# A change to a kernel

A Trainium2 kernel in raw Bass. Each change is traced through the code before it is run; then its result is given, and at the end why.

## The inputs

From the reference program:

~~~python
kernel_name = 'mk_seq_preln_d1_jaxref_r4_102af7'
~~~

The reference program's inputs, by name, type and shape:

~~~text
L0_attn_x: float32 [8, 512, 256]
L0_attn_qkv_w: float32 [768, 256]
L0_attn_out_w: float32 [256, 256]
L0_ffn_w1_w: float32 [1024, 256]
L0_ffn_w1_s: float32 [1024]
L0_ffn_w2_w: float32 [1024, 256]
L0_ffn_w2_s: float32 [1024]
L0_ffn_h1_w: float32 [1024, 1024]
L0_ffn_h1_s: float32 [1024]
L0_ffn_h2_w: float32 [1024, 1024]
L0_ffn_h2_s: float32 [1024]
L0_ffn_w3_w: float32 [256, 1024]
L0_ffn_w3_s: float32 [256]
~~~

## The kernel

This version passes the check below. Parts that the changes do not touch are left out, as marked.

~~~python
import concourse.bass as bass
from concourse import mybir
from contextlib import ExitStack
F32 = mybir.dt.float32
F32R = mybir.dt.float32r
U16 = mybir.dt.uint16
I32 = mybir.dt.int32
ALU = mybir.AluOpType
ACT = mybir.ActivationFunctionType
AX = mybir.AxisListType
P = 128
NB, SEQ, EMB = 8, 512, 256
HEADS, HD = 16, 16
HID = 1024
NT = SEQ // P
NF = EMB // P
NH = HID // P
HPT = P // HD
NGLOB = 4
SCALE = HD ** -0.5
LN_EPS = 1e-5
FAR_OFF = 3.0e38
UH = 4
UNITS = NT * HEADS // UH
GROUPS = HEADS // UH
LATER = UNITS - GROUPS
FAR = UNITS - 2 * GROUPS
KEYS = 2 * P
COLS = KEYS + NGLOB
SM_RING = 3
STAT_RING = 4
PARTS = 4
PAIRS = HEADS // 2
SPLIT_SCALE = (-SCALE, 1.0)
Q_PARTS, K_PARTS = (0, 0, 1, 1), (2, 3, 2, 3)
SAVES = PARTS
T_LAG, PV_LAG = 2, 3
HALVES = 2 * UNITS
GATED = NH
DEEP = 2 * NH
HALF = SEQ // 2
STEPS = UNITS + NT
SLOTS, SLOT = NH, HID
H1_AT, H2_AT, DN_AT, UP_AT = 0, NH, 2 * NH, 2 * NH + 2
CHUNKS = UP_AT + 4
DN_SLOTS, UP_SLOTS = (0, 1), (2, 3, 4, 5)
FIRST = {0: H1_AT, 1: H1_AT + 1, 2: UP_AT, 3: UP_AT + 1, 4: UP_AT + 2, 5: UP_AT + 3, 6: H1_AT + 6, 7: H1_AT + 7}
OTHERS = [n for n in range(CHUNKS) if n not in FIRST.values()]
EARLY = 6
CHECKS = (SLOTS + EARLY) // 2
DOWN_BANKS = (2, 3, 0, 1)
GATED_BANKS = ((2, 3), (0, 1))
GELU_TILES = ((0, 4), (4, 6), (6, 7), (7, 8))
BEFORE = ("t0", "t1", "gs", "vg")
ROUND = ("t0", "t1", "qk0", "qk1", "qk2", "qk3", "o0", "gs", "o1", "pg0", "o2", "n0", "pg1", "n1", "n2", "o3",
         "vg", "n3")
LN1_STEPS, QK_STEP, GS_STEP = (1, 2), 3, 8
def wait(engine, semaphore, value):
    if value > 0:
        engine.wait_ge(semaphore, value)
def layer_kernel(nc, x, qkvT, outT, ffn_w, ffn_s, s3row, rope, mask, small, out):
    x_v = x.rearrange("b (t p) e -> b p t e", p=P)
    out_v = out.rearrange("b (t p) e -> b t p e", p=P)
    qk_scratch = [[nc.dram_tensor(f"qk_scratch{c % 2}{f}", (2, PAIRS // NF, P, SEQ), F32, kind="Internal").ap()
                   for f in range(NF)] for c in range(2)]
    w_scratch = nc.dram_tensor("w_scratch", (P, CHUNKS * SLOT), F32, kind="Internal").ap()
    W_UP, W_H1 = 0, 2 * NF * HID
    W_H2 = W_H1 + NH * HID
    W_DN = W_H2 + NH * HID
    def chunk_of_weights(n):
        if n < DN_AT:
            layer, m = divmod(n, NH)
            at = (W_H1, W_H2)[layer]
            return ffn_w[:, at:at + NH * HID].rearrange("p (k o) -> p k o", o=HID)[:, :, m * P:(m + 1) * P]
        if n < UP_AT:
            at = W_DN + (n - DN_AT) * SLOT
            return ffn_w[:, at:at + SLOT].rearrange("p (k o) -> p k o", o=P)
        m = 2 * (n - UP_AT)
        return ffn_w[:, W_UP:W_H1].rearrange("p (u o) -> p u o", o=HID)[:, :, m * P:(m + 2) * P]
    ctx = ExitStack()
    with ctx:
        def sem(name):
            return ctx.enter_context(nc.semaphore(name))
        base = (nc.sbuf_base + 31) // 32 * 32
        arena_bytes = (nc.sbuf_usable_end - base) // 32 * 32 - 64
        ctx.enter_context(nc.sbuf_tensor("arena", [P, arena_bytes // 4], F32))
        used = [base]
        def sb(name, shape, dt=F32, at=None):
            size = 4
            for n in shape[1:]:
                size *= n
            if at is None:
                at = used[0]
                used[0] = (at + size + 31) // 32 * 32
                assert used[0] <= base + arena_bytes, (name, used[0] - base, arena_bytes)
            return nc.alloc_sbuf_tensor_at(name, shape, dt, offset=at)
        W = sb("W", [P, SLOTS, SLOT], F32R)
# ... lines 98 to 115 left out
        PT = sb("PT", [P, 2, 2, UH, P])
# ... lines 117 to 133 left out
        inv_sum = sb("inv_sum", [P, EMB])
        rinv_wide = sb("rinv_wide", [P, HEADS, HD])
        Vg = sb("Vg", [HEADS * NGLOB, EMB])
        xnG = sb("xnG", [P, NF, HEADS, NGLOB])
        PgT = sb("PgT", [HEADS * NGLOB, P])
        Kg = sb("Kg", [P, NF, HPT, NGLOB])
        Pg = sb("Pg", [P, 2, NF, UH, 2, NGLOB])
        Gs = sb("Gs", [P, 2, HEADS, NGLOB])
        Gs_next = sb("Gs_next", [P, 2, HEADS, NGLOB])
        gmin = sb("gmin", [P, 2, HEADS])
        gmin_next = sb("gmin_next", [P, 2, HEADS])
        smin = sb("smin", [P, STAT_RING, UH])
        rowsum = sb("rowsum", [P, 2, HEADS])
        rinv = sb("rinv", [P, HEADS])
        bn1 = sb("bn1", [P, NT, 6])
        mv1 = sb("mv1", [P, NT, 2])
# ... lines 150 to 164 left out
        consts = sb("consts", [P, small.shape[1]])
        vg_mask = sb("vg_mask", [HEADS * NGLOB, HEADS])
        at = 0
        ident = consts[:, at:at + P]
# ... lines 169 to 172 left out
        at += 1
        assert at + UH * NGLOB + 4 * UH == small.shape[1]
        def unit_scores(n, lo=0, hi=KEYS):
            return Sm[:, n % SM_RING, :, lo:hi]
        bank = [ctx.enter_context(nc.psum_tensor(f"bank{i}", [P, 512], F32)) for i in range(8)]
        MISC = bank[6]
        def qk_bank(b, n):
            return MISC if b else bank[n]
        consts_loaded = sem("consts_loaded")
        qkv_loaded = sem("qkv_loaded")
# ... lines 183 to 222 left out
        v_done = sem("v_done")
        v_kept = sem("v_kept")
# ... lines 225 to 227 left out
        vg_done = sem("vg_done")
        vg_kept = sem("vg_kept")
# ... lines 230 to 242 left out
        glob_kept = sem("glob_kept")
        pv_done = sem("pv_done")
        pv_kept = sem("pv_kept")
        o_done = sem("o_done")
        x1_added = sem("x1_added")
# ... lines 248 to 268 left out
        N_CONST = 4
        def has_a(r):
            return r + 1 < NB
        def has_q(r):
            return r + 2 < NB
        def tile_at(n, lag):
            i, rest = divmod(n - lag, GROUPS)
            return i if rest == 0 and 0 <= i < NT else None
        @block.sync
        def _(sp):
            def save_split(b, f, kind):
                sp.wait_ge(split_done, 2 * NF * b + 2 * f + kind + 1)
                if b >= 2:
                    if kind:
                        sp.wait_ge(k_stacked[f], 16 * (b - 1))
                    else:
                        sp.wait_ge(q_stacked[f], 32 * NT * (b - 1))
                rows = qk_scratch[b % 2][f][kind].rearrange("s (e a d) c -> a s e d c", e=2, a=PARTS)
                for part, source in enumerate((Q_PARTS, K_PARTS)[kind]):
                    sp.dma_start(rows[part].rearrange("s e d c -> (s e) d c"),
                                 split[:, source, :].bitcast(F32)).then_inc(split_saved[f][kind], 16)
            def load_queries(b, t, f):
                if t == 0:
                    sp.wait_ge(split_saved[f][0], 16 * SAVES * (b + 1))
                used = UNITS * b + GROUPS * (t - 1) + GROUPS // NF * (f + 1)
                wait(sp, s_done, 2 * used)
                pairs = slice(f * PAIRS // NF, (f + 1) * PAIRS // NF)
                for half in range(2):
                    rows = slice(half * PARTS * HD, (half + 1) * PARTS * HD)
                    sp.dma_start(Qs[rows, pairs, half, :].bitcast(F32),
                                 qk_scratch[b % 2][f][0].rearrange("s p c -> p s c")[rows, :, t * P:(t + 1) * P])\
                        .then_inc(q_stacked[f], 16)
            def load_keys(b, f):
                sp.wait_ge(split_saved[f][1], 16 * SAVES * (b + 1))
                wait(sp, s_done, HALVES * b)
                sp.dma_start(Ks[:, f * PAIRS // NF:(f + 1) * PAIRS // NF, :].bitcast(F32),
                             qk_scratch[b % 2][f][1].rearrange("s p c -> p s c")).then_inc(k_stacked[f], 16)
            def load_first_stacks(b):
                for f in range(NF):
                    load_queries(b, 0, f)
                    load_keys(b, f)
            def save_weights(n):
                src = chunk_of_weights(n)
                sp.dma_start(w_scratch[:, n * SLOT:(n + 1) * SLOT].rearrange("p (k o) -> p k o", o=src.shape[2]), src)\
                    .then_inc(scratch_written[n], 16)
            def load_weights(n, slot):
                sp.wait_ge(scratch_written[n], 16)
                sp.dma_start(W[:, slot, :].bitcast(F32), w_scratch[:, n * SLOT:(n + 1) * SLOT])\
                    .then_inc(w_loaded[slot], 16)
            def stage_weights(j):
                src = chunk_of_weights(FIRST[j] if j < SLOTS else OTHERS[j - SLOTS])
                dst = stage_a[:, j, :] if j < SLOTS else stage_b[:, j - SLOTS, :]
                sp.dma_start(dst.rearrange("p (k o) -> p k o", o=src.shape[2]), src).then_inc(stage_loaded[j // 2], 16)
            def stage_late(j):
                sp.wait_ge(low_summed, j // 2 + 1)
                sp.wait_ge(w_placed, j + 1)
                src = chunk_of_weights(OTHERS[EARLY + j])
                sp.dma_start(stage_a[:, j, :].rearrange("p (k o) -> p k o", o=src.shape[2]), src)\
                    .then_inc(late_loaded[j], 16)
            def load_x(b):
                wait(sp, rope_done, 2 * NF * b)
                sp.dma_start(x_in[:, :, :], x_v[b]).then_inc(x_loaded, 16)
            def load_x1(b):
                if b:
                    sp.wait_ge(y_copied, 16 * b)
                    sp.wait_ge(xn2_done, NT * b)
                sp.dma_start(x1[:, :, :], x_v[b]).then_inc(x1_loaded, 16)
            def store_y(b):
                for t in range(NT):
                    sp.wait_ge(y_done, NT * b + t + 1)
                    sp.dma_start(out_v[b, t], y_acc[:, t, :]).then_inc(y_stored, 16)
            def copy_x1(b):
                if b:
                    sp.wait_ge(y_stored, 16 * NT * b)
                else:
                    sp.wait_ge(low_summed, CHECKS + 1)
                sp.wait_ge(x1_added, NT * (b + 1))
                sp.dma_start(y_acc[:, :, :], x1[:, :, :]).then_inc(y_copied, 16)
            def beside_attention(r):
                deep = max(r, 0) * DEEP
                for n in range(UNITS):
                    if has_a(r) and n % 2 and n < LATER:
                        load_queries(r + 1, n // GROUPS + 1, n % GROUPS // 2)
                    if r >= 0:
# ... lines 353 to 355 left out
                        elif n - NH in DN_SLOTS:
                            load_weights(DN_AT + n - NH, n - NH)
                        elif r + 1 < NB:
                            if n - NH in UP_SLOTS:
                                load_weights(UP_AT + UP_SLOTS.index(n - NH), n - NH)
# ... lines 361 to 369 left out
                    if has_q(r):
                        if n in (4, 5, 6, 7):
                            save_split(r + 2, (n - 4) // 2, n % 2)
                        if n == 8 and r + 3 < NB:
                            load_x(r + 3)
                if has_q(r):
# ... lines 376 to 395 left out
            for n in OTHERS[4:]:
                save_weights(n)
            for r in range(NB):
                if r:
                    sp.wait_ge(down_done, NT * r)
# ... lines 401 to 403 left out
                copy_x1(r)
                if r + 1 < NB:
                    load_x1(r + 1)
                sp.wait_ge(gated_done, GATED * (r + 1))
                for slot in UP_SLOTS:
                    load_weights(H1_AT + slot, slot)
                beside_attention(r)
            store_y(NB - 1)
            sp.wait_ge(y_stored, 16 * NT * NB)
        @block.tensor
        def _(pe):
            def misc_free(r, name):
                if r == -2:
                    order, n = BEFORE, BEFORE.index(name)
                    before = (r, order[n - 1]) if n else None
                else:
                    order = [u for u in ROUND if has_q(r) or u[0] in "opn"]
                    n = order.index(name)
                    if n:
                        before = (r, order[n - 1])
                    else:
                        before = (r - 1, "n3") if r >= 0 else (-2, "vg")
                if before is None:
                    return
                r, name = before
                a, b, i = r + 1, r + 2, int(name[-1]) if name[-1].isdigit() else 0
                done, count = {
                    "t": (xnT_done, NF * b + i + 1), "q": (rot_done, 2 * NF * b + i + 1), "g": (gs_kept, b + 1),
                    "v": (vg_kept, b + 1), "o": (x1_added, NT * a + i + 1), "p": (glob_kept, 2 * a + i + 1),
                    "n": (x2lo_done, NT * a + i + 1)}[name[0]]
                wait(pe, done, count)
            def ln1_transposes(r, half):
                b = r + 2
                misc_free(r, f"t{half}")
                for t in (2 * half, 2 * half + 1):
                    pe.wait_ge(xn1_done, NT * b + t + 1)
                    for f in range(NF):
                        mm = nc.tensor.transpose(MISC[:, f * 2 * P + t % 2 * P:f * 2 * P + (t % 2 + 1) * P],
                                                 x_in[:, t, f * P:(f + 1) * P], ident)
                mm.then_inc(ln1_turned, 1)
            def qk_projection(r, n):
                b, f, kind = r + 2, n // 2, n % 2
                if b:
                    misc_free(r, f"qk{n}")
                if n == 0:
                    pe.wait_ge(xnT_done, NF * (b + 1))
                col = kind * EMB + f * P
                for kk in range(NF):
                    mm = nc.tensor.matmul(qk_bank(b, n)[:, :], qkv_w[:, kk, col:col + P], xnT[:, kk, :],
                                          start=(kk == 0), stop=(kk == NF - 1))
                mm.then_inc(qk_done, 1)
            def global_scores(r):
                b = r + 2
                misc_free(r, "gs")
                pe.wait_ge(kg_done, b + 1)
                for i in range(2):
                    for f in range(NF):
                        col = (i * NF + f) * HPT * NGLOB
                        mm = nc.tensor.matmul(MISC[:, col:col + HPT * NGLOB], q[:, f, (i + 2) * P:(i + 3) * P],
                                              Kg[:, f, :, :].rearrange("p h j -> p (h j)"), start=True, stop=True)
                mm.then_inc(g_done, 1)
            def v_projection(r):
                b = r + 2
                for t in range(NT):
                    if t < 2:
                        wait(pe, (prev_kept, cur_kept)[t], (LATER, UNITS)[t] * (b - 1))
                    else:
                        pe.wait_ge(v_kept, 2 * NT * b + 2 * (t - 1))
                    for kk in range(NF):
                        mm = nc.tensor.matmul(bank[4 + t % 2][:, 0:EMB], xnT[:, kk, t * P:(t + 1) * P],
                                              qkv_w[:, kk, 2 * EMB:3 * EMB], start=(kk == 0), stop=(kk == NF - 1))
                    mm.then_inc(v_done, 1)
            def values_of_first(r):
                b = r + 2
                misc_free(r, "vg")
                pe.wait_ge(xg_done, b + 1)
                for kk in range(NF):
                    mm = nc.tensor.matmul(MISC[0:HEADS * NGLOB, 0:EMB],
                                          xnG[:, kk, :, :].rearrange("p h j -> p (h j)"),
                                          qkv_w[:, kk, 2 * EMB:3 * EMB], start=(kk == 0), stop=(kk == NF - 1))
                mm.then_inc(vg_done, 1)
            def scores(a, n):
                i, g = n // GROUPS, n % GROUPS
                if g % 2 == 0:
                    pe.wait_ge(q_stacked[g // 2], 32 * (NT * a + i + 1))
                    if i == 0:
                        pe.wait_ge(k_stacked[g // 2], 16 * (a + 1))
                if a == 0 and n == 0:
                    pe.wait_ge(q_zeroed, 2)
                if n:
                    pe.wait_ge(s_free, HALVES * a + 2 * n)
                elif a:
                    pe.wait_ge(mul_done, GATED * a - 1)
                else:
                    pe.wait_ge(rot_done, 2 * NF)
                lo = 0 if i else P
                for half in range(2):
                    for c2 in range(2):
                        pair = g * UH // 2 + c2
                        mm = nc.tensor.matmul(bank[2 + half][:, c2 * KEYS + lo:(c2 + 1) * KEYS],
                                              Qs[:, pair, half, :],
                                              Ks[:, pair, i * P + lo - P:(i + 1) * P], start=True, stop=True)
                    mm.then_inc(s_done, 1)
            def turn_cur(a, n):
                pe.wait_ge(exp_done, UNITS * a + n + 1)
                if n:
                    pe.wait_ge(cur_kept, UNITS * a + n)
                else:
                    pe.wait_ge(v_kept, 2 * NT * (a + 1))
                for c in range(UH):
                    mm = nc.tensor.transpose(bank[5][:, c * P:(c + 1) * P], unit_scores(n, P)[:, c, :], ident)
                mm.then_inc(cur_turned, 1)
            def turn_prev(a, n):
                if n < GROUPS:
                    return
                wait(pe, prev_kept, LATER * a + n - GROUPS)
                for c in range(UH):
                    mm = nc.tensor.transpose(bank[4][:, c * P:(c + 1) * P], Sm[:, n % SM_RING, c, 0:P], ident)
                mm.then_inc(prev_turned, 1)
            def turn_globals(r, i):
                a = r + 1
                misc_free(r, f"pg{i}")
                pe.wait_ge(pg_done, FAR * a + GROUPS * (i + 1))
                nc.tensor.transpose(MISC[0:HEADS * NGLOB, 0:P], Pg[:, i, :, :, :, :].rearrange("p f c u j -> p (f c u j)"),
                                    ident).then_inc(glob_turned, 1)
            def weighted_values(a, n):
                i, g = n // GROUPS, n % GROUPS
                f = g * UH // HPT
                pe.wait_ge(cur_kept, UNITS * a + n + 1)
                if i:
                    pe.wait_ge(prev_kept, LATER * a + n - GROUPS + 1)
                if g == 0:
                    wait(pe, pv_kept, NT * a + i)
                out = bank[7][:, f * P:(f + 1) * P]
                v = (v_even, v_odd)[g % 2]
                for side in ((1, 0) if i else (1,)):
                    for c in range(UH):
                        col = f * P + 32 * c
                        mm = nc.tensor.matmul(out[32 * c:32 * c + 32, :], v[:, i - 1 + side, col:col + 32],
                                              PT[:, n % 2, side, c, :], start=(g == 0 and side == 1),
                                              stop=(g == GROUPS - 1 and side == (0 if i else 1) and i < 2),
                                              skip_group_check=True)
                if g == GROUPS - 1:
                    if i > 1:
                        pe.wait_ge(vg_kept, a + 1)
                        pe.wait_ge(glob_kept, 2 * a + i - 1)
                        for f in range(NF):
                            mm = nc.tensor.matmul(bank[7][:, f * P:(f + 1) * P], Vg[:, f * P:(f + 1) * P], PgT[:, :],
                                                  start=False, stop=(f == NF - 1), skip_group_check=True)
                    pe.wait_ge(rinv_spread, NT * a + i + 1)
                    for f in range(NF):
                        mm = nc.tensor.transpose(
                            bank[7][:, EMB + f * P:EMB + (f + 1) * P],
                            rinv_wide[:, f * HPT:(f + 1) * HPT, :].rearrange("p h d -> p (h d)"), ident)
                mm.then_inc(pv_done, 1)
            def out_projection(r, i):
                a = r + 1
                misc_free(r, f"o{i}")
                pe.wait_ge(pv_kept, NT * a + i + 1)
                for f in range(NF):
                    mm = nc.tensor.matmul(MISC[:, 0:EMB], featT[:, f, i * P:(i + 1) * P], out_w[:, f, :],
                                          start=(f == 0), stop=(f == NF - 1))
                mm.then_inc(o_done, 1)
            def ln2_transposes(r, i):
                a = r + 1
                misc_free(r, f"n{i}")
                pe.wait_ge(xn2_done, NT * a + i + 1)
                for f in range(NF):
                    mm = nc.tensor.transpose(MISC[:, f * P:(f + 1) * P], xn2[:, i, f * P:(f + 1) * P], ident)
                mm.then_inc(ln2_turned, 1)
            def gated_tile(r, m, general):
                if m < 2:
# ... lines 576 to 589 left out
                for u in range(2):
                    for kk in range(NF):
                        col = ((u * NF + kk) * 2 + m % 2) * P
                        lhsT = W[:, slot, col:col + P]
                        for part, h in enumerate((x2_hi, x2_lo)):
                            rhs = h[:, kk, :]
                            if general:
                                rhs = rhs.bitcast(F32)
                            mm = nc.tensor.matmul(bank[GATED_BANKS[m % 2][u]][:, :],
                                                  lhsT.bitcast(F32) if general else lhsT, rhs,
                                                  start=(kk == 0 and part == 0), stop=(kk == NF - 1 and part == 1))
                mm.then_inc(gated_done, 1)
            def deep_quarter(r, n, quarter, general):
                layer, m = n // NH, n % NH
                h_hi, h_lo = ((a_hi, a_lo), (b_hi, b_lo))[layer]
                if quarter == 0:
# ... lines 606 to 611 left out
                    if m in DN_SLOTS:
                        wait(pe, w_loaded[m], 16 * (3 * r + layer))
                    elif m in UP_SLOTS:
                        pe.wait_ge(w_loaded[m], 16 * (3 * r + 1 + layer))
                    else:
                        wait(pe, w_loaded[m], 16 * (2 * r + layer))
                for kk in (2 * quarter, 2 * quarter + 1):
                    if n == 0:
# ... lines 620 to 623 left out
                    for part, h in enumerate((h_hi, h_lo)):
                        rhs = h[:, kk, :]
                        if general:
                            rhs = rhs.bitcast(F32)
                        mm = nc.tensor.matmul(bank[n % 2][:, :], lhsT.bitcast(F32) if general else lhsT, rhs,
                                              start=(kk == 0 and part == 0), stop=(kk == NH - 1 and part == 1))
                if quarter == 3:
                    mm.then_inc(deep_done, 1)
            def down_tile(r, t, general):
                if t < 2:
# ... lines 634 to 642 left out
                for kk in range(NH):
# ... lines 644 to 646 left out
                    for part, h in enumerate((a_hi, a_lo)):
                        lhsT = h[:, kk, t * P:(t + 1) * P]
                        if general:
                            lhsT = lhsT.bitcast(F32)
                        mm = nc.tensor.matmul(bank[DOWN_BANKS[t]][:, 0:EMB], lhsT,
                                              rhs.bitcast(F32) if general else rhs,
                                              start=(kk == 0 and part == 0), stop=(kk == NH - 1 and part == 1))
                mm.then_inc(down_done, 1)
            def step(r, n, general):
                a, with_a, with_q, with_f = r + 1, has_a(r), has_q(r), r >= 0
                t, u = n - T_LAG, n - PV_LAG
                if with_a and n < UNITS:
# ... lines 659 to 677 left out
                if with_f and n >= DEEP:
                    down_tile(r, n - DEEP, general)
                if with_q and n in LN1_STEPS:
                    ln1_transposes(r, n - LN1_STEPS[0])
                if with_q and 0 <= n - QK_STEP < 2 * NF:
                    qk_projection(r, n - QK_STEP)
                if with_q and n == GS_STEP:
# ... lines 685 to 692 left out
            def beside_attention(r, general):
                for n in range(STEPS):
                    step(r, n, general)
                if has_q(r):
                    v_projection(r)
                    values_of_first(r)
# ... lines 699 to 713 left out
            def rounds(general):
                for r in range(NB):
                    ln2_transposes(r - 1, NT - 1)
                    for m in range(NH):
                        gated_tile(r, m, general)
                    beside_attention(r, general)
# ... lines 720 to 724 left out
        def _(act):
            def keep_xnT(r, half):
                act.wait_ge(ln1_turned, NF * (r + 2) + half + 1)
                nc.scalar.copy(xnT[:, :, half * HALF:(half + 1) * HALF],
                               MISC[:, :].rearrange("p (f q) -> p f q", f=NF)).then_inc(xnT_done, 1)
            def split_hi(r, n):
                b, f, kind = r + 2, n // 2, n % 2
                act.wait_ge(rope_done, 2 * NF * b + n + 1)
                wait(act, split_saved[1 - f][kind], 16 * SAVES * (b + f))
                nc.scalar.activation(split[:, 2 * kind, :], (q, k)[kind][:, f, :], ACT.Copy,
                                     scale=SPLIT_SCALE[kind]).then_inc(qkhi_done, 1)
            def keep_v(r):
                b = r + 2
                if b:
                    act.wait_ge(pv_done, UNITS * b)
                else:
                    act.wait_ge(v_zeroed, 2)
                for t in range(NT):
                    act.wait_ge(v_done, NT * b + t + 1)
                    for unit, v in enumerate((v_even, v_odd)):
                        half = lambda tile: tile.rearrange("p (c u d) -> p c u d", u=2, d=HD)[:, :, unit, :]
                        nc.scalar.copy(half(v[:, t, :]), half(bank[4 + t % 2][:, 0:EMB])).then_inc(v_kept, 1)
            def exponentials(a, n):
                i, g, r = n // GROUPS, n % GROUPS, n % STAT_RING
# ... lines 749 to 760 left out
            def keep_prev(a, n):
                act.wait_ge(prev_turned, LATER * a + n - GROUPS + 1)
                wait(act, pv_done, UNITS * a + n - 1)
                nc.scalar.copy(PT[:, n % 2, 0, :, :].rearrange("p c q -> p (c q)"), bank[4][:, :])\
                    .then_inc(prev_kept, 1)
            def keep_globals(a, i):
                act.wait_ge(glob_turned, 2 * a + i + 1)
                wait(act, pv_done, UNITS * a + (3 * GROUPS if i else 0))
                nc.scalar.copy(PgT[:, :], MISC[0:HEADS * NGLOB, 0:P]).then_inc(glob_kept, 1)
            def gelu(r, layer, part):
                m0, m1 = GELU_TILES[part]
                sums, full, hi = ((b_sum, b_act, b_hi), (a_sum, a_act, a_hi))[layer]
                act.wait_ge(sum_kept, DEEP * r + NH * layer + m1)
                nc.scalar.activation(full[:, m0:m1, :], sums[:, m0:m1, :], ACT.Gelu)
                nc.scalar.activation(hi[:, m0:m1, :], sums[:, m0:m1, :], ACT.Gelu).then_inc(gelu_done, 1)
            def keep_x2hi(a, i):
                act.wait_ge(ln2_turned, NT * a + i + 1)
                nc.scalar.copy(x2_hi[:, :, i * P:(i + 1) * P],
                               MISC[:, 0:EMB].rearrange("p (f q) -> p f q", f=NF)).then_inc(x2hi_done, 1)
            def check_weights(n):
                if n < CHECKS:
                    act.wait_ge(stage_loaded[n], 32)
                    words = stage_a[:, 2 * n:2 * n + 2, :] if n < SLOTS // 2 else stage_b[:, 2 * n - SLOTS:2 * n - SLOTS + 2, :]
                    words = words.rearrange("p s c -> p (s c)").bitcast(U16)
                    halves = words[:, 0:4 * SLOT:2]
                else:
                    act.wait_ge(late_seen, SLOTS - 1)
                    halves = seen[:, :].bitcast(U16)[:, 0:2 * SLOT:2]
                wait(act, low_summed, n)
                nc.scalar.activation(halves if n == CHECKS else junk[:, :], halves, ACT.Copy,
                                     accum_out=low_sum[:, n:n + 1]).then_inc(low_summed, 1)
            def gated(r):
                def up_hi(m):
                    act.wait_ge(mul_done, GATED * r + m + 1)
                    nc.scalar.copy(a_hi[:, m, :], a_act[:, m, :]).then_inc(uphi_done, 1)
                keep_x2hi(r, NT - 1)
                for m in range(NH):
                    act.wait_ge(gated_done, GATED * r + m + 1)
                    if m >= 2:
                        act.wait_ge(mul_done, GATED * r + m - 1)
                    nc.scalar.activation(silu[:, m % 2, :], bank[GATED_BANKS[m % 2][0]][:, :], ACT.Silu,
                                         scale=scales[:, 0, m:m + 1]).then_inc(silu_done, 1)
                    if m:
                        up_hi(m - 1)
                up_hi(NH - 1)
            def beside_attention(r):
                a, with_a, with_q, with_f = r + 1, has_a(r), has_q(r), r >= 0
                for n in range(STEPS):
                    if with_q and n - 1 in LN1_STEPS:
                        keep_xnT(r, n - 1 - LN1_STEPS[0])
                    if with_q and 0 <= n - QK_STEP - 2 < 2 * NF:
                        split_hi(r, n - QK_STEP - 2)
                    if with_f and n in (NH, 2 * NH):
# ... lines 814 to 833 left out
                    if r == -1 and n == UNITS:
                        check_weights(CHECKS)
                if with_q:
                    keep_v(r)
            keep_xnT(-2, 0)
# ... lines 839 to 847 left out
            beside_attention(-1)
            for r in range(NB):
                gated(r)
                beside_attention(r)
        @block.vector
        def _(dve):
            def ln1_stats(b, t):
                if t == 0:
                    dve.wait_ge(x_loaded, 16 * (b + 1))
                nc.vector.bn_stats(bn1[:, t, :], x_in[:, t, :]).then_inc(bn1_done, 1)
                dve.wait_ge(bn1_done, NT * b + t + 1)
                nc.vector.bn_aggr(mv1[:, t, :], bn1[:, t, :]).then_inc(mv1_done, 1)
            def ln1_apply(b, t):
                dve.wait_ge(rstd1_done, NT * b + t + 1)
                nc.vector.tensor_scalar(x_in[:, t, :], x_in[:, t, :], mv1[:, t, 0:1], rstd1[:, t:t + 1],
                                        ALU.subtract, ALU.mult).then_inc(xn1_done, 1)
            def rotary(b, n):
                dst = (q, k)[n % 2][:, n // 2, :]
                dve.wait_ge(qk_done, 2 * NF * b + n + 1)
                if n >= 2:
                    dve.wait_ge(rope_done, 2 * NF * b + n - 1)
                nc.vector.tensor_tensor(dst, qk_bank(b, n)[:, :], cos_sin[:, 0, :], ALU.mult).then_inc(cos_done, 1)
                nc.vector.stream_shuffle(rot[:, n % 2, :], qk_bank(b, n)[:, :], [p ^ 1 for p in range(32)])\
                    .then_inc(rot_done, 1)
            def split_lo(b, n):
                f, kind = n // 2, n % 2
                dve.wait_ge(qkhi_done, 2 * NF * b + n + 1)
                nc.vector.scalar_tensor_tensor(split[:, 2 * kind + 1, :], (q, k)[kind][:, f, :], SPLIT_SCALE[kind],
                                               split[:, 2 * kind, :].bitcast(F32), ALU.mult, ALU.subtract)\
                    .then_inc(split_done, 1)
            def global_keys(b):
                dve.wait_ge(rope_done, 2 * NF * (b + 1))
                nc.vector.tensor_tensor(
                    Kg[:, :, :, :], k[:, :, 0:NGLOB].unsqueeze(2).broadcast_to([P, NF, HPT, NGLOB]),
                    headmask.unsqueeze(1).unsqueeze(3).broadcast_to([P, NF, HPT, NGLOB]), ALU.mult).then_inc(kg_done, 1)
            def keep_global_scores(b):
                dve.wait_ge(g_done, b + 1)
                wait(dve, gs_current, b)
                nc.vector.tensor_copy(Gs_next[:, :, :, :].rearrange("p i h j -> p (i h j)"),
                                      MISC[:, 0:2 * HEADS * NGLOB]).then_inc(gs_kept, 1)
                dve.wait_ge(gs_kept, b + 1)
                nc.vector.tensor_reduce(gmin_next[:, :, :].rearrange("p i h -> p (i h)"),
                                        Gs_next[:, :, :, :].rearrange("p i h j -> p (i h) j"),
                                        AX.X, ALU.min).then_inc(gmin_done, 1)
            def take_global_min(b):
                dve.wait_ge(gmin_done, b + 1)
                nc.vector.tensor_copy(gmin[:, :, :], gmin_next[:, :, :]).then_inc(gmin_current, 1)
            def keep_vg(b):
                dve.wait_ge(vg_done, b + 1)
                if b == 0:
                    dve.wait_ge(mask_made, 1)
                nc.vector.tensor_tensor(
                    Vg[:, :].rearrange("p (h d) -> p h d", d=HD),
                    MISC[0:HEADS * NGLOB, 0:EMB].rearrange("p (h d) -> p h d", d=HD),
                    vg_mask[:, :].unsqueeze(2).broadcast_to([HEADS * NGLOB, HEADS, HD]), ALU.mult).then_inc(vg_kept, 1)
            def masked_min(a, n):
                i, g, r = n // GROUPS, n % GROUPS, n % STAT_RING
                lo = 0 if i else P
                if n >= GROUPS + SM_RING:
                    dve.wait_ge(prev_turned, LATER * a + n - SM_RING - GROUPS + 1)
                elif n >= SM_RING:
                    dve.wait_ge(cur_turned, UNITS * a + n - SM_RING + 1)
                if n == 2 * GROUPS:
                    dve.wait_ge(gmin_current, a + 1)
                for half in range(2):
                    dve.wait_ge(s_done, HALVES * a + 2 * n + half + 1)
                    for c2 in range(2):
                        c = 2 * c2 + half
                        h = g * UH + c
                        tt = nc.vector.tensor_tensor_reduce(
                            out=unit_scores(n, lo)[:, c, :], in0=bank[2 + half][:, c2 * KEYS + lo:(c2 + 1) * KEYS],
                            in1=msk[:, int(i == 1), lo:KEYS], scale=1.0,
                            scalar=gmin[:, i - 2, h:h + 1] if i > 1 else FAR_OFF,
                            op0=ALU.add, op1=ALU.min, accum_out=smin[:, r, c:c + 1])
                    tt.then_inc(s_free, 1)
            def inverse_sums(a, i):
                dve.wait_ge(exp_done, UNITS * a + GROUPS * (i + 1))
                wait(dve, rinv_spread, NT * a + i)
                nc.vector.reciprocal(rinv[:, :], rowsum[:, i % 2, :]).then_inc(rinv_done, 1)
            def keep_cur(a, n):
                dve.wait_ge(cur_turned, UNITS * a + n + 1)
                wait(dve, pv_done, UNITS * a + n - 1)
                nc.vector.tensor_copy(PT[:, n % 2, 1, :, :].rearrange("p c q -> p (c q)"), bank[5][:, :])\
                    .then_inc(cur_kept, 1)
            def keep_heads(a, i):
                dve.wait_ge(pv_done, UNITS * a + GROUPS * (i + 1))
                nc.vector.tensor_copy(inv_sum[:, :], bank[7][:, EMB:2 * EMB]).then_inc(inv_done, 1)
                dve.wait_ge(inv_done, NT * a + i + 1)
                nc.vector.tensor_tensor(featT[:, :, i * P:(i + 1) * P],
                                        bank[7][:, 0:EMB].rearrange("p (f q) -> p f q", f=NF),
                                        inv_sum[:, :].rearrange("p (f q) -> p f q", f=NF), ALU.mult)\
                    .then_inc(pv_kept, 1)
            def residual(a, i):
                dve.wait_ge(o_done, NT * a + i + 1)
                if i == 0:
                    dve.wait_ge(x1_loaded, 16 * (a + 1))
                nc.vector.tensor_tensor(x1[:, i, :], x1[:, i, :], MISC[:, 0:EMB], ALU.add).then_inc(x1_added, 1)
                dve.wait_ge(x1_added, NT * a + i + 1)
                nc.vector.bn_stats(bn2[:, i, :], x1[:, i, :]).then_inc(bn2_done, 1)
                dve.wait_ge(bn2_done, NT * a + i + 1)
                nc.vector.bn_aggr(mv2[:, i, :], bn2[:, i, :]).then_inc(mv2_done, 1)
            def ln2_apply(a, i):
                dve.wait_ge(rstd2_done, NT * a + i + 1)
                nc.vector.tensor_scalar(xn2[:, i, :], x1[:, i, :], mv2[:, i, 0:1], rstd2[:, i:i + 1],
                                        ALU.subtract, ALU.mult).then_inc(xn2_done, 1)
            def keep_x2lo(a, i):
                dve.wait_ge(x2hi_done, NT * a + i + 1)
                nc.vector.tensor_tensor(
                    x2_lo[:, :, i * P:(i + 1) * P], MISC[:, 0:EMB].rearrange("p (f q) -> p f q", f=NF),
                    x2_hi[:, :, i * P:(i + 1) * P].bitcast(F32), ALU.subtract).then_inc(x2lo_done, 1)
            def keep_sum(r, n):
                layer, m = n // NH, n % NH
                dve.wait_ge(deep_done, DEEP * r + n + 1)
                nc.vector.tensor_scalar((b_sum, a_sum)[layer][:, m, :], bank[n % 2][:, :],
                                        scales[:, 2 + layer, m:m + 1], None, ALU.mult).then_inc(sum_kept, 1)
            def finish_y(r, t):
                ps = bank[DOWN_BANKS[t]][:, 0:EMB]
                dve.wait_ge(down_done, NT * r + t + 1)
                nc.vector.tensor_tensor(ps, ps, s3[:, :], ALU.mult).then_inc(down_scaled, 1)
                if t == 0:
                    dve.wait_ge(y_copied, 16 * (r + 1))
                dve.wait_ge(down_scaled, NT * r + t + 1)
                nc.vector.tensor_tensor(y_acc[:, t, :], y_acc[:, t, :], ps, ALU.add).then_inc(y_done, 1)
            def look_at_late(j):
                if j == 1:
                    dve.wait_ge(low_summed, CHECKS)
                    dve.wait_ge(late_loaded[0], 16)
                else:
                    dve.wait_ge(late_seen, j - 1)
                dve.wait_ge(late_loaded[j], 16)
                words = [stage_a[:, i, :].bitcast(I32) for i in (0, j)]
                nc.vector.tensor_tensor(seen[:, :], words[0] if j == 1 else seen[:, :], words[1], ALU.bitwise_or)\
                    .then_inc(late_seen, 1)
            def low_bits():
                dve.wait_ge(low_summed, CHECKS + 1)
                nc.vector.tensor_reduce(low_all[:, :], low_sum[:, :], AX.X, ALU.max).then_inc(low_found, 1)
                dve.wait_ge(low_added, 1)
                nc.vector.tensor_scalar(low_int[:, :], bank[0][0:1, 0:1], 0.0, None, ALU.is_lt).then_inc(low_ready, 1)
            def gated(r):
                ln2_apply(r, NT - 1)
                keep_x2lo(r, NT - 1)
                for m in range(NH):
                    dve.wait_ge(silu_done, GATED * r + m + 1)
                    nc.vector.scalar_tensor_tensor(a_act[:, m, :], bank[GATED_BANKS[m % 2][1]][:, :],
                                                   scales[:, 1, m:m + 1], silu[:, m % 2, :], ALU.mult, ALU.mult)\
                        .then_inc(mul_done, 1)
            def beside_attention(r):
                a, b, with_a, with_q, with_f = r + 1, r + 2, has_a(r), has_q(r), r >= 0
                for n in range(STEPS):
                    if with_f and 0 <= n - 1 < DEEP:
                        keep_sum(r, n - 1)
                    if with_q and 0 <= n - QK_STEP - 1 < 2 * NF:
                        rotary(b, n - QK_STEP - 1)
                    if with_q and n == GS_STEP + 1:
                        keep_global_scores(b)
                    if with_a:
                        if (i := tile_at(n, 7)) is not None:
                            keep_heads(a, i)
                        if n == UNITS + 1:
                            inverse_sums(a, NT - 1)
                        if n < UNITS:
                            masked_min(a, n)
                        if 0 <= n - T_LAG < UNITS:
# ... lines 1011 to 1021 left out
                    if with_f and 0 <= n - DEEP - 1 < NT:
                        finish_y(r, n - DEEP - 1)
                    if with_q:
                        if n == 0:
                            for t in range(NT):
                                ln1_stats(b, t)
                        if n == 1:
                            for t in range(NT):
                                ln1_apply(b, t)
                        if 0 <= n - QK_STEP - 2 < 2 * NF:
                            split_lo(b, n - QK_STEP - 2)
                        if n == GS_STEP:
                            global_keys(b)
                        if n == UNITS:
                            take_global_min(b)
                    if r == -1 and 1 <= n - 4 < SLOTS:
                        look_at_late(n - 4)
                if with_a:
                    residual(a, NT - 1)
                if with_f:
                    finish_y(r, NT - 1)
                if with_q:
                    keep_vg(b)
            for t in range(NT):
                ln1_stats(0, t)
            for t in range(NT):
                ln1_apply(0, t)
            dve.wait_ge(consts_loaded, 16)
            nc.vector.tensor_reduce(vg_mask[:, :], ident[0:HEADS * NGLOB, 0:HEADS * NGLOB]
                                    .rearrange("p (h j) -> p h j", j=NGLOB), AX.X, ALU.add).then_inc(mask_made, 1)
            dve.wait_ge(rope_loaded, 16)
            for n in range(2 * NF):
                rotary(0, n)
                if n:
                    split_lo(0, n - 1)
            global_keys(0)
            split_lo(0, 2 * NF - 1)
            keep_global_scores(0)
            take_global_min(0)
            keep_vg(0)
            dve.wait_ge(attn_loaded, 16 * N_CONST)
            beside_attention(-1)
            low_bits()
            for r in range(NB):
                gated(r)
                beside_attention(r)
        @block.gpsimd
        def _(pool):
            def rsqrt(b, t, mv, ve, rstd, stats, ve_done, done):
                pool.wait_ge(stats, NT * b + t + 1)
                nc.gpsimd.tensor_scalar(ve[:, t:t + 1], mv[:, t, 1:2], LN_EPS, None, ALU.add).then_inc(ve_done, 1)
                pool.wait_ge(ve_done, NT * b + t + 1)
                nc.gpsimd.tensor_tensor(rstd[:, t:t + 1], ve[:, t:t + 1], minus_half, ALU.pow).then_inc(done, 1)
            def ln1(b):
                for t in range(NT):
                    rsqrt(b, t, mv1, ve1, rstd1, mv1_done, ve1_done, rstd1_done)
            def spread_first(b):
                pool.wait_ge(xnT_done, NF * b + 1)
                wait(pool, vg_done, b)
                nc.gpsimd.tensor_copy(xnG[:, :, :, :], xnT[:, :, 0:NGLOB].unsqueeze(2).broadcast_to([P, NF, HEADS, NGLOB]))\
                    .then_inc(xg_done, 1)
            def rotary(b, n):
                dst = (q, k)[n % 2][:, n // 2, :]
                pool.wait_ge(rot_done, 2 * NF * b + n + 1)
                nc.gpsimd.tensor_tensor(rot[:, n % 2, :], rot[:, n % 2, :], cos_sin[:, 1, :], ALU.mult)\
                    .then_inc(sin_done, 1)
                pool.wait_ge(sin_done, 2 * NF * b + n + 1)
                pool.wait_ge(cos_done, 2 * NF * b + n + 1)
                nc.gpsimd.tensor_tensor(dst, dst, rot[:, n % 2, :], ALU.add).then_inc(rope_done, 1)
            def take_global_scores(b):
                pool.wait_ge(gs_kept, b + 1)
                wait(pool, gs_placed, FAR * b)
                nc.gpsimd.tensor_copy(Gs[:, :, :, :].rearrange("p i h j -> p (i h j)"),
                                      Gs_next[:, :, :, :].rearrange("p i h j -> p (i h j)")).then_inc(gs_current, 1)
            def spread_rinv(a, i):
                pool.wait_ge(rinv_done, NT * a + i + 1)
                wait(pool, pv_done, UNITS * a + GROUPS * i)
                nc.gpsimd.tensor_copy(rinv_wide[:, :, :], rinv[:, :].unsqueeze(2).broadcast_to([P, HEADS, HD]))\
                    .then_inc(rinv_spread, 1)
            def place_global(a, n):
                i, g, m = n // GROUPS, n % GROUPS, n - SM_RING
                if n == 2 * GROUPS:
                    pool.wait_ge(gs_current, a + 1)
                if m >= 2 * GROUPS:
                    pool.wait_ge(pg_done, FAR * a + m - 2 * GROUPS + 1)
                elif a:
                    pool.wait_ge(pg_done, FAR * a)
                nc.gpsimd.tensor_copy(unit_scores(n, KEYS, COLS), Gs[:, i - 2, g * UH:(g + 1) * UH, :])\
                    .then_inc(gs_placed, 1)
            def pack_global(a, n):
                i, g = n // GROUPS, n % GROUPS
                pool.wait_ge(exp_done, UNITS * a + n + 1)
                if g == 0:
                    wait(pool, glob_turned, 2 * (a - 1) + i - 1)
                nc.gpsimd.tensor_copy(Pg[:, i - 2, g // 2, :, g % 2, :], Sm[:, n % SM_RING, :, KEYS:COLS])\
                    .then_inc(pg_done, 1)
            def ln2(a, i):
                rsqrt(a, i, mv2, ve2, rstd2, mv2_done, ve2_done, rstd2_done)
                if i >= NT - 2:
                    return
                pool.wait_ge(rstd2_done, NT * a + i + 1)
                if i == 0 and a + 1 < NB:
                    pool.wait_ge(split_done, 2 * NF * (a + 2))
                    pool.wait_ge(kg_done, a + 2)
                nc.gpsimd.tensor_scalar(xn2[:, i, :], x1[:, i, :], mv2[:, i, 0:1], rstd2[:, i:i + 1],
                                        ALU.subtract, ALU.mult).then_inc(xn2_done, 1)
            def place_weights(slot):
                pool.wait_ge(stage_loaded[slot // 2], 32)
                nc.gpsimd.tensor_copy(W[:, slot, :], stage_a[:, slot, :]).then_inc(w_placed, 1)
            def deep_lo(r, layer, part):
                hi, lo, full = ((b_hi, b_lo, b_act), (a_hi, a_lo, a_act))[layer]
                pool.wait_ge(gelu_done, 2 * len(GELU_TILES) * r + len(GELU_TILES) * layer + part + 1)
                for m in range(*GELU_TILES[part]):
                    nc.gpsimd.tensor_tensor(lo[:, m, :], full[:, m, :], hi[:, m, :].bitcast(F32), ALU.subtract)\
                        .then_inc(deep_split, 1)
            def gated(r):
                ln2(r, NT - 1)
                for m in range(NH):
                    pool.wait_ge(uphi_done, GATED * r + m + 1)
                    nc.gpsimd.tensor_tensor(a_lo[:, m, :], a_act[:, m, :], a_hi[:, m, :].bitcast(F32),
                                            ALU.subtract).then_inc(up_split, 1)
            def beside_attention(r):
                a, b, with_a, with_q, with_f = r + 1, r + 2, has_a(r), has_q(r), r >= 0
                for n in range(STEPS):
                    if with_f and n in (NH, 2 * NH):
                        deep_lo(r, n // NH - 1, 2)
                        deep_lo(r, n // NH - 1, 3)
                    if with_a:
# ... lines 1150 to 1153 left out
                        if n < UNITS + 1 and (i := tile_at(n, 8)) is not None:
                            ln2(a, i)
                    if with_q and n == 0:
                        ln1(b)
                    if with_q and n == QK_STEP:
                        spread_first(b)
                    if with_q and 0 <= n - QK_STEP - 1 < 2 * NF:
                        rotary(b, n - QK_STEP - 1)
                    if with_f and n % NH == 5 and n < 2 * NH:
# ... lines 1163 to 1165 left out
                    if with_a and 2 * GROUPS <= n - 1 < UNITS:
                        pack_global(a, n - 1)
                    if with_q and n == UNITS:
                        take_global_scores(b)
            for unit, v in enumerate((v_odd, v_even)):
                nc.gpsimd.memset(v[:, :, :].rearrange("p t (c u d) -> p (t c) u d", u=2, d=HD)[:, :, unit, :], 0.0)\
                    .then_inc(v_zeroed, 1)
            pool.wait_ge(v_zeroed, 2)
            for half in range(2):
                rows = slice((1 - half) * PARTS * HD, (2 - half) * PARTS * HD)
                wait(pool, q_zeroed, half)
                nc.gpsimd.memset(Qs[rows, :, half, :].bitcast(F32), 0.0).then_inc(q_zeroed, 1)
            pool.wait_ge(q_zeroed, 2)
# ... lines 1179 to 1191 left out
def rope_tables(np):
    inv_freq = (np.float32(1.0) / np.float32(10000.0)
                ** (np.arange(0, HD, 2, dtype=np.float32) / np.float32(HD))).astype(np.float32)
    freqs = np.outer(np.arange(SEQ, dtype=np.float32), inv_freq).astype(np.float32)
    emb = np.concatenate([freqs, freqs], -1)
    sign = np.where(np.arange(HD) % 2 == 0, -1.0, 1.0).astype(np.float32)
    cos = np.tile(np.cos(emb).T, (HPT, 1))
    sin = np.tile((np.sin(emb) * sign).T, (HPT, 1))
    return np.ascontiguousarray(np.stack([cos, sin], 1).astype(np.float32))
def masks(np):
    qi, kj = np.arange(P)[:, None], np.arange(P)[None, :]
    before, own = np.where(kj >= qi, 0.0, FAR_OFF), np.where(kj <= qi, 0.0, FAR_OFF)
# ... lines 1204 to 1209 left out
    pick[:NGLOB] = np.tile(np.eye(NGLOB, dtype=np.float32), (1, UH))
    vg = np.zeros((P, 2, UH, 2), np.float32)
# ... lines 1212 to 1216 left out
def kernel(**inputs):
# ... lines 1218 to 1221 left out
    def tiled(a):
        return np.ascontiguousarray(a.reshape(-1, P, a.shape[-1]).transpose(1, 0, 2))
# ... lines 1224 to 1237 left out
    for name, a in arrays.items():
        feed[f"in_{name}"] = np.ascontiguousarray(a)
        args.append(nc.dram_tensor(f"in_{name}", a.shape, mybir.dt.from_np(a.dtype), kind="ExternalInput").ap())
    args.append(nc.dram_tensor("y", (NB, SEQ, EMB), F32, kind="ExternalOutput").ap())
# ... lines 1242 to 1245 left out
~~~

## The check

Each version is built for the chip and then run in the instruction-level simulator with its race detector on. The run must end, and the outputs must be finite and agree with the reference within bounds. A version can fail by a data race, a semaphore race, a deadlock, NaN or inf, wrong values, a read of memory that it has not written, or a refusal by the build. The simulator fills memory that was never written with NaN and refuses most reads of bytes that still belong to an earlier tile.

## Change 1, to the kernel above

~~~diff
--- before.py
+++ after.py
@@ -51,9 +51,9 @@
 DOWN_BANKS = (2, 3, 0, 1)
 GATED_BANKS = ((2, 3), (0, 1))
 GELU_TILES = ((0, 4), (4, 6), (6, 7), (7, 8))
-BEFORE = ("t0", "t1", "gs", "vg")
+BEFORE = ("t0", "t1", "gs")
 ROUND = ("t0", "t1", "qk0", "qk1", "qk2", "qk3", "o0", "gs", "o1", "pg0", "o2", "n0", "pg1", "n1", "n2", "o3",
-         "vg", "n3")
+         "n3")
 LN1_STEPS, QK_STEP, GS_STEP = (1, 2), 3, 8
 def wait(engine, semaphore, value):
     if value > 0:
@@ -422,14 +422,14 @@
                     if n:
                         before = (r, order[n - 1])
                     else:
-                        before = (r - 1, "n3") if r >= 0 else (-2, "vg")
+                        before = (r - 1, "n3") if r >= 0 else (-2, "gs")
                 if before is None:
                     return
                 r, name = before
                 a, b, i = r + 1, r + 2, int(name[-1]) if name[-1].isdigit() else 0
                 done, count = {
                     "t": (xnT_done, NF * b + i + 1), "q": (rot_done, 2 * NF * b + i + 1), "g": (gs_kept, b + 1),
-                    "v": (vg_kept, b + 1), "o": (x1_added, NT * a + i + 1), "p": (glob_kept, 2 * a + i + 1),
+                    "o": (x1_added, NT * a + i + 1), "p": (glob_kept, 2 * a + i + 1),
                     "n": (x2lo_done, NT * a + i + 1)}[name[0]]
                 wait(pe, done, count)
             def ln1_transposes(r, half):
@@ -475,10 +475,10 @@
                     mm.then_inc(v_done, 1)
             def values_of_first(r):
                 b = r + 2
-                misc_free(r, "vg")
                 pe.wait_ge(xg_done, b + 1)
+                wait(pe, pv_kept, NT * b)
                 for kk in range(NF):
-                    mm = nc.tensor.matmul(MISC[0:HEADS * NGLOB, 0:EMB],
+                    mm = nc.tensor.matmul(bank[7][0:HEADS * NGLOB, 0:EMB],
                                           xnG[:, kk, :, :].rearrange("p h j -> p (h j)"),
                                           qkv_w[:, kk, 2 * EMB:3 * EMB], start=(kk == 0), stop=(kk == NF - 1))
                 mm.then_inc(vg_done, 1)
@@ -534,6 +534,8 @@
                     pe.wait_ge(prev_kept, LATER * a + n - GROUPS + 1)
                 if g == 0:
                     wait(pe, pv_kept, NT * a + i)
+                    if i == 0:
+                        pe.wait_ge(vg_kept, a + 1)
                 out = bank[7][:, f * P:(f + 1) * P]
                 v = (v_even, v_odd)[g % 2]
                 for side in ((1, 0) if i else (1,)):
@@ -545,7 +547,6 @@
                                               skip_group_check=True)
                 if g == GROUPS - 1:
                     if i > 1:
-                        pe.wait_ge(vg_kept, a + 1)
                         pe.wait_ge(glob_kept, 2 * a + i - 1)
                         for f in range(NF):
                             mm = nc.tensor.matmul(bank[7][:, f * P:(f + 1) * P], Vg[:, f * P:(f + 1) * P], PgT[:, :],
@@ -898,7 +899,7 @@
                     dve.wait_ge(mask_made, 1)
                 nc.vector.tensor_tensor(
                     Vg[:, :].rearrange("p (h d) -> p h d", d=HD),
-                    MISC[0:HEADS * NGLOB, 0:EMB].rearrange("p (h d) -> p h d", d=HD),
+                    bank[7][0:HEADS * NGLOB, 0:EMB].rearrange("p (h d) -> p h d", d=HD),
                     vg_mask[:, :].unsqueeze(2).broadcast_to([HEADS * NGLOB, HEADS, HD]), ALU.mult).then_inc(vg_kept, 1)
             def masked_min(a, n):
                 i, g, r = n // GROUPS, n % GROUPS, n % STAT_RING
@@ -986,6 +987,8 @@
             def gated(r):
                 ln2_apply(r, NT - 1)
                 keep_x2lo(r, NT - 1)
+                if r + 1 < NB:
+                    keep_vg(r + 1)
                 for m in range(NH):
                     dve.wait_ge(silu_done, GATED * r + m + 1)
                     nc.vector.scalar_tensor_tensor(a_act[:, m, :], bank[GATED_BANKS[m % 2][1]][:, :],
@@ -1040,8 +1043,6 @@
                     residual(a, NT - 1)
                 if with_f:
                     finish_y(r, NT - 1)
-                if with_q:
-                    keep_vg(b)
             for t in range(NT):
                 ln1_stats(0, t)
             for t in range(NT):
~~~

### Trace

1. The diff, hunk by hunk.
- `BEFORE` and `ROUND` lose "vg", the entry for the first-token values in the use order of MISC (bank 6).
- `misc_free`: the predecessor of round -1's first use becomes `(-2, "gs")`, and the "v" entry leaves the table.
- `values_of_first`: its `misc_free` goes, `wait(pe, pv_kept, NT * b)` arrives, and the output moves to `bank[7][0:64, 0:256]`.
- `weighted_values`: `pe.wait_ge(vg_kept, a + 1)` moves from the global product (i > 1) to i == 0, g == 0.
- `keep_vg` reads bank 7.
- DVE: `keep_vg(b)` leaves the end of `beside_attention(r)`, and `keep_vg(r + 1)` enters `gated(r)` after `keep_x2lo`.

2. Does the shortened order still protect MISC? In the prologue, "t0" has no predecessor, "t1" waits for `xnT_done` 1 and "gs" waits for `xnT_done` 2. Round -1's "t0" takes `(-2, "gs")`, so b = 0 and the wait is `gs_kept` ≥ 1. That increment sits on the `tensor_copy` that reads `MISC[:, 0:2 * HEADS * NGLOB]`; the later minimum reads Gs_next, not MISC. At round -1 the last MISC reader before t0 is therefore finished.

3. The other changed predecessor is that of "n3". For `ln2_transposes(r - 1, 3)` it is now "o3" of round r-1, where a = r, so the wait is `x1_added` ≥ 4r + 4. `residual(r, 3)` makes that increment in the instruction that reads `MISC[:, 0:EMB]`. First trip r = 0: value 4; middle r = 4: 20; last r = 7: 32. Rounds without a q part already had this predecessor, because their filter keeps only "o", "p" and "n" names. Every other pair in the list is unchanged. The lookup key "v" is asked for by no remaining name. The remaining calls on MISC partly lie in the left-out lines of step and the PE prologue, so they cannot be checked in full.

4. Can the new write into bank 7 meet the old contents still being read? `values_of_first(r)` runs after the attention of a = r + 1 = b - 1. The wait is `pv_kept` ≥ 4b = 4(a + 1). For r = -1 that is 4, for r = 2 it is 16, and for r = 5 (b = 7, the last with q) it is 28. `keep_heads(a, 3)` increments `pv_kept` on its second instruction, which reads `bank[7][:, 0:EMB]`. Its first, which reads columns 256:512, was already waited for through `inv_done`. Both reads are over before the matmul. For b = 0 the value is 0 and no wait is issued; no printed PE code uses bank 7 before the first weighted values.

5. Does the DVE reach that count before it needs anything from this matmul? `tile_at(n, 7)` gives i = 3 when n - 7 = 12, so n = 19. STEPS = 20, so the call is inside the loop. Its own wait is `pv_done` 16(a + 1), made by PE before `values_of_first`. No cycle here.

6. Can PE overwrite bank 7 before `keep_vg` has read it? The next printed writer is `weighted_values(b, 0)`, with i = 0 and g = 0. It waits for `vg_kept` ≥ a + 1 with a = b, exactly the increment on the `keep_vg(b)` read. Nothing in `gated_tile` as printed touches bank 7: it uses `GATED_BANKS`, banks 0 to 3. `v_projection` uses 4 and 5, `scores` 2 and 3, `turn_cur` and `turn_prev` 5 and 4. Collision of PE writes with the DVE read is closed by that wait.

7. Do the moved calls match the counts? `gated(r)` calls `keep_vg(r + 1)`, which waits for `vg_done` r + 2. `keep_vg(0)` remains in the prologue. r = 0: `vg_done` 2, made by `values_of_first(-1)`, b = 1. r = 3: 5, from b = 4. r = 6: 8, from b = 7. r = 7 is excluded by `r + 1 < NB`, and `has_q(6)` is false, so no product is left unread. Eight `vg_kept` increments meet waits 1 to 8 for a = 0 to 7.

8. Does the later place of `keep_vg` deadlock? On DVE, `gated(r)` first does `ln2_apply(r, 3)` and `keep_x2lo(r, 3)`. The latter needs `x2hi_done` from ACT, which needs `ln2_turned` from PE. PE issues `ln2_transposes(r - 1, 3)` after `values_of_first(r - 1)`, and neither waits for `vg_kept`. `misc_free` for n3 waits only for `residual`, earlier on the DVE. Then `keep_vg` finds `vg_done` present. PE's gated matmuls do not wait on it in the printed lines, and `weighted_values(r + 1, 0)` comes at step 3 of the attention, when DVE has finished `gated(r)`. In round -1 the wait is `vg_kept` 1 from the prologue. The chain runs forward.

9. Vg itself: does the later write hit an unfinished read, or an early read miss the write? PE reads Vg for batch b - 1 at i = 2 and 3 before `values_of_first`. The Trainium skill's TensorE page says matmuls start and complete in program order, so `vg_done` b + 1 covers those reads. The reads for batch b follow the i = 0 wait on the same queue, so dropping the wait at i > 1 loses nothing.

10. Do the accumulate bits in bank 7 survive? `values_of_first` starts at kk = 0, stops at kk = 1, and leaves bits set in partitions 0-63, columns 0-255. The Trainium skill's PSUM page says a first matmul clears the whole bank on its quadrants. At `weighted_values(b, 0)`, all four c have `start=(g == 0 and side == 1)` true and write quadrants 0 to 3 in turn, so all bits clear. Unit 2 writes the f = 1 columns without start, finds clear bits and overwrites. No Vg partial leaks into the sums. Before the new group, the i = 3 chain has ended with `stop=(f == NF - 1)` and two transposes, so no open group is destroyed.

11. Did something else lean on the removed waits? xnG: `spread_first(b)` waits for `vg_done` b, kept. xnT: ACT's next write waits for `ln1_turned`, and PE issues that transpose after its own readers and after `xg_done`, which covers Pool's read. q and Kg: DVE has passed `g_done` in `keep_global_scores` before the next rotary. None passes through `vg_kept`.

12. Operand legality: `keep_vg` has one PSUM input and the SBUF mask, both at partition 0, and writes SBUF. The output is 64 × 256 fp32, 1 KiB per partition, within one bank. No space is added.

13. Weighing: no fault was found. The riskiest new use is that of bank 7, with its DVE read now in the gated phase; it is closed before by `wait(pe, pv_kept, NT * b)` and after by `pe.wait_ge(vg_kept, a + 1)` at i == 0. What remains is an unseen line that uses bank 7 or asks for "vg". The forecast is a pass.

Verdict before the run: it passes the check (chance of passing: 90 in 100).

### Result

The version passed the check. It also gave the right result on a Trainium2 chip.

## Why change 1 passed

A near version failed with a data race:

~~~text
PsumBankConflict: PSUM bank conflict (core 0): Activation READ(bank5) and the earlier PE WRITE(bank5) both use PSUM bank 5, partitions 0-31, and nothing orders them: the earlier instruction is PE instruction #30 and engine Activation is only synchronized with PE instructions through #24.
Prior Instruction I-1269 :  PE Matmult out=[dt.float32@bank5_set+256:[[512, 64], [1, 256]]] in=[dt.float32@qkv_w_106_set+1280:[[1536, 128], [1, 256]], dt.float32@xnG_84_set+64:[[128, 128], [1, 64]]] start_tensor_calc=False stop_tensor_calc=True tile_size=(128, 64) tile_position=(0, 0)  update:S[vg_done]++1
[cut]
~~~

From that version to this one:

~~~diff
--- before.py
+++ after.py
@@ -477,6 +477,7 @@
                 b = r + 2
                 pe.wait_ge(xg_done, b + 1)
+                wait(pe, pv_kept, NT * b)
                 for kk in range(NF):
-                    mm = nc.tensor.matmul(bank[5][0:HEADS * NGLOB, EMB:2 * EMB],
+                    mm = nc.tensor.matmul(bank[7][0:HEADS * NGLOB, 0:EMB],
                                           xnG[:, kk, :, :].rearrange("p h j -> p (h j)"),
                                           qkv_w[:, kk, 2 * EMB:3 * EMB], start=(kk == 0), stop=(kk == NF - 1))
@@ -510,5 +511,4 @@
                 else:
                     pe.wait_ge(v_kept, 2 * NT * (a + 1))
-                    pe.wait_ge(vg_kept, a + 1)
                 for c in range(UH):
                     mm = nc.tensor.transpose(bank[5][:, c * P:(c + 1) * P], unit_scores(n, P)[:, c, :], ident)
@@ -535,4 +535,6 @@
                 if g == 0:
                     wait(pe, pv_kept, NT * a + i)
+                    if i == 0:
+                        pe.wait_ge(vg_kept, a + 1)
                 out = bank[7][:, f * P:(f + 1) * P]
                 v = (v_even, v_odd)[g % 2]
@@ -546,5 +548,4 @@
                 if g == GROUPS - 1:
                     if i > 1:
-                        pe.wait_ge(vg_kept, a + 1)
                         pe.wait_ge(glob_kept, 2 * a + i - 1)
                         for f in range(NF):
@@ -899,5 +900,5 @@
                 nc.vector.tensor_tensor(
                     Vg[:, :].rearrange("p (h d) -> p h d", d=HD),
-                    bank[5][0:HEADS * NGLOB, EMB:2 * EMB].rearrange("p (h d) -> p h d", d=HD),
+                    bank[7][0:HEADS * NGLOB, 0:EMB].rearrange("p (h d) -> p h d", d=HD),
                     vg_mask[:, :].unsqueeze(2).broadcast_to([HEADS * NGLOB, HEADS, HD]), ALU.mult).then_inc(vg_kept, 1)
             def masked_min(a, n):
~~~

The change could most easily have broken at the bank taken for the first-token values. `values_of_first` follows `v_projection`, whose last wait (t = 3) covers only the `v_kept` of tile 1. ACT's `keep_v` may still be reading tile 3 from bank 5.

The near version wrote `bank[5][0:HEADS * NGLOB, EMB:2 * EMB]` there. Its message names the PE write that updates `vg_done` and an Activation read of bank 5, with nothing ordering them. The cut message does not name the reader; it is likely `keep_v`'s copy of tile 3. Disjoint columns do not help: the Trainium skill's PSUM page says two engines on one bank and quadrant collide whatever the address.

This version writes `bank[7]`, which ACT does not read in the printed lines. Its printed readers besides `keep_vg` are the two instructions of `keep_heads`, and `wait(pe, pv_kept, NT * b)` covers both, since the second waits for the first through `inv_done`. At b = 0 no wait is issued, and no printed line uses bank 7 before. On the other side, `pe.wait_ge(vg_kept, a + 1)` at i == 0 holds the next sums until `keep_vg` has read.

The trace in hindsight. The forecast was right. Steps 4 and 6 decided it: `pv_kept` at 4b closes the old reads of bank 7 (4, 16 and 28 for b = 1, 4 and 7), and `vg_kept` at a + 1 holds back the next writer. Step 8 rightly found no cycle in the later `keep_vg`, and step 10 rightly showed the start flags clearing the bits it leaves. 

Steps 3 and 13 left open the calls in omitted lines of step and the PE prologue. The passing run settles those for the simulator; the right result on the chip settles them there for that run.

To carry over. When a matmul output moves to another PSUM bank, list that bank's last readers on every engine and its next writer. Check that a counted wait covers each, even where the columns are disjoint.
